# A change to a kernel

A Trainium2 kernel in Tile. Each change is traced through the code before it is run; then its result is given, and at the end why.

## The inputs

The reference program's inputs, by name, type and shape:

~~~text
x: float32 [16, 128, 256]
ctx_2048: float32 [16, 128, 256]
L0_attn_Wq: float32 [256, 2048]
L0_attn_bq: float32 [2048]
L0_attn_Wcmp: float32 [256, 1]
L0_attn_bcmp: float32 [1]
L0_attn_Wk: float32 [256, 128]
L0_attn_bk: float32 [128]
L0_attn_Wv: float32 [256, 128]
L0_attn_bv: float32 [128]
L0_attn_Wlk: float32 [256, 2048]
L0_attn_blk: float32 [2048]
L0_attn_Wlv: float32 [256, 2048]
L0_attn_blv: float32 [2048]
L0_attn_qn_w: float32 [128]
L0_attn_kn_w: float32 [128]
L0_attn_Wo: float32 [2048, 256]
L0_attn_bo: float32 [256]
L0_xattn_Wq: float32 [256, 256]
L0_xattn_bq: float32 [256]
L0_xattn_Wkv: float32 [256, 512]
L0_xattn_bkv: float32 [512]
L0_xattn_Wp: float32 [256, 256]
L0_xattn_bp: float32 [256]
L0_ffn_w_gate_up: float32 [2048, 256]
L0_ffn_w_down: float32 [256, 1024]
L1_attn_Wq: float32 [256, 256]
L1_attn_Wk: float32 [256, 256]
L1_attn_Wv: float32 [256, 256]
L1_attn_Wo: float32 [256, 256]
L1_xattn_context_lens: int32 [1]
L1_xattn_Wq: float32 [256, 256]
L1_xattn_bq: float32 [256]
L1_xattn_gq: float32 [256]
L1_xattn_Wk: float32 [256, 256]
L1_xattn_bk: float32 [256]
L1_xattn_gk: float32 [256]
L1_xattn_Wv: float32 [256, 256]
L1_xattn_bv: float32 [256]
L1_xattn_Wk_img: float32 [256, 256]
L1_xattn_bk_img: float32 [256]
L1_xattn_gk_img: float32 [256]
L1_xattn_Wv_img: float32 [256, 256]
L1_xattn_bv_img: float32 [256]
L1_xattn_Wo: float32 [256, 256]
L1_xattn_bo: float32 [256]
L1_ffn_gate_w: float32 [16, 256]
L1_ffn_w1: float32 [16, 352, 256]
L1_ffn_w2: float32 [16, 256, 176]
L1_ffn_shared_w1: float32 [704, 256]
L1_ffn_shared_w2: float32 [256, 352]
~~~

## The kernel

This version passes the check below. Parts that the changes do not touch are left out, as marked.

~~~python
import math
from contextlib import ExitStack
import numpy as np
import concourse.bass as bass
import concourse.tile as tile
from concourse import mybir
from concourse._compat import with_exitstack
from concourse.masks import make_identity
F32 = mybir.dt.float32
BF16 = mybir.dt.bfloat16
U8 = mybir.dt.uint8
U16 = mybir.dt.uint16
# ... lines 13 to 15 left out
PSUM = bass.MemoryType.PSUM
P = 128
HID = 256
NB = 16
NT = NB * P
NG = 4
G = 512
# ... lines 23 to 30 left out
def decoder(ctx: ExitStack, tc: tile.TileContext, w: dict, out: bass.AP):
    nc = tc.nc
    const = ctx.enter_context(tc.tile_pool(name="const", bufs=1))
# ... lines 34 to 38 left out
    xs = [const.tile([P, HID], F32, name=f"x{t}") for t in range(NB)]
# ... lines 40 to 55 left out
    def load_w(pool, name, engine=None):
# ... lines 57 to 59 left out
        (engine or nc.sync).dma_start(out=t, in_=ap.rearrange("(k p) n -> p k n", p=P))
# ... lines 61 to 67 left out
    def rsqrt(dst, src, scale, eps):
        nc.scalar.activation(dst, src, AF.Ln, bias=eps, scale=scale)
        nc.scalar.activation(dst, dst, AF.Exp, scale=-0.5)
    def norm(g, last=False):
        mv = stat.tile([P, 4, 2], F32, tag="ln_mv", name="ln_mv")
        for i in range(4):
            st = stat.tile([P, 6], F32, tag="ln_st", name="ln_st")
            nc.vector.bn_stats(out=st, in_=xs[4 * g + i])
# ... lines 76 to 78 left out
        for i in range(4):
            t = 4 * g + i
            nc.vector.tensor_scalar(
                xs[t], xs[t], mv[:, i, 0:1], rstd[:, i : i + 1], ALU.subtract, ALU.mult
            )
            if last:
                nc.sync.dma_start(out=out[t * P : (t + 1) * P, :], in_=xs[t])
    def norm_T(g, k, psum, tag):
        pt = psum.tile([P, 4, P], F32, tag=tag, name="ln_pt")
        for i in range(4):
            nc.tensor.transpose(pt[:, i, :], xs[4 * g + i][:, k * P : (k + 1) * P], ident)
        nc.scalar.copy(xT[g][:, k, :], pt.rearrange("p a b -> p (a b)"))
    pair_mv = {}
    def norm_pair_stats(t):
        if t % 2 == 0:
            pair_mv[t // 2] = stat.tile([P, 2, 2], F32, tag="np_mv", name="np_mv")
        st = stat.tile([P, 6], F32, tag="ln_st", name="ln_st")
        nc.vector.bn_stats(out=st, in_=xs[t])
        nc.vector.bn_aggr(out=pair_mv[t // 2][:, t % 2, :], in_=st)
    def norm_pair(q):
        mv = pair_mv.pop(q)
        rstd = stat.tile([P, 2], F32, tag="np_rstd", name="np_rstd")
        nc.gpsimd.tensor_scalar(rstd, mv[:, :, 1], 1.0, 1e-5, ALU.mult, ALU.add)
        nc.gpsimd.tensor_tensor(rstd, rstd, mhalf, ALU.pow)
        shift = stat.tile([P, 2], F32, tag="np_shift", name="np_shift")
        nc.gpsimd.tensor_scalar(shift, mv[:, :, 0], -1.0, 0.0, ALU.mult, ALU.add)
        nc.gpsimd.tensor_tensor(shift, shift, rstd, ALU.mult)
        for i in range(2):
            x = xs[2 * q + i]
            nc.gpsimd.tensor_scalar(x, x, rstd[:, i : i + 1], shift[:, i : i + 1], ALU.mult, ALU.add)
    def norm_pair_T(q, psum, tag):
        pt = psum.tile([P, 2, 2, P], F32, tag=tag, name="ln_pt")
        for k in range(2):
            for i in range(2):
                nc.tensor.transpose(pt[:, k, i, :], xs[2 * q + i][:, k * P : (k + 1) * P], ident)
        return pt
    def norm_pair_xT(q, pt):
        at = slice((q % 2) * 2 * P, (q % 2) * 2 * P + 2 * P)
# ... lines 117 to 122 left out
    NH, D = 16, 128
    NC4 = P // 4
    NK = NC4 + P
    with ExitStack() as ph:
        pool = ph.enter_context(tc.tile_pool(name="l0a", bufs=1))
        wk = ph.enter_context(tc.tile_pool(name="l0a_k", bufs=2))
        ps = ph.enter_context(tc.tile_pool(name="l0a_ps", bufs=2, space=PSUM))
        wcmp = pool.tile([P, 2, 1], F32, name="wcmp")
        nc.sync.dma_start(out=wcmp, in_=w["L0_attn_Wcmp"].rearrange("(k p) n -> p k n", p=P))
        rope_t = pool.tile([P, 4, 32], F32, name="rope_t")
        nc.sync.dma_start(out=rope_t, in_=w["rope"])
        bcmp = load_row(pool, w["L0_attn_bcmp"], "bcmp")
        bk_c = load_row(pool, w["L0_attn_bk"], "bk_c")
        bv_c = load_row(pool, w["L0_attn_bv"], "bv_c")
        qn = load_row(pool, w["L0_attn_qn_w"], "qn")
        kn = load_row(pool, w["L0_attn_kn_w"], "kn")
        wts, bias = {}, {}
        for hg in range(4):
            cols = slice(hg * G, (hg + 1) * G)
            for nm in ("Wlk", "Wq", "Wlv"):
                t = wts[nm, hg] = pool.tile([P, 2, G], F32, name=f"{nm}_{hg}")
                nc.sync.dma_start(
                    out=t, in_=w[f"L0_attn_{nm}"].rearrange("(k p) n -> p k n", p=P)[:, :, cols]
                )
            for nm in ("blk", "bq"):
                bias[nm, hg] = load_row(pool, w[f"L0_attn_{nm}"][cols], f"{nm}_{hg}")
            if hg == 0:
                wk_c = load_w(pool, "L0_attn_Wk")
                wv_c = load_w(pool, "L0_attn_Wv")
            t = wts["Wo", hg] = pool.tile([P, 4, HID], F32, name=f"Wo_{hg}")
            nc.sync.dma_start(out=t, in_=w["L0_attn_Wo"][cols, :].rearrange("(h p) n -> p h n", p=P))
        blv = pool.tile([P, NH], F32, name="blv")
        nc.gpsimd.dma_start(out=blv, in_=w["L0_attn_blv"].rearrange("(h p) -> p h", p=P))
        bo = load_row(pool, w["L0_attn_bo"], "bo0")
        for t in range(NB):
            nc.sync.dma_start(out=xs[t], in_=w["x"][t * P : (t + 1) * P, :])
        mask = pool.tile([P, 2, NK], BF16, name="mask")
        nc.gpsimd.memset(mask, 0.0)
        for h in range(2):
            for cols, base, step in ((slice(0, NC4), -3, -4), (slice(NC4, NK), 0, -1)):
                nc.gpsimd.affine_select(
                    out=mask[:, h, cols],
                    in_=mask[:, h, cols],
                    compare_op=ALU.is_ge,
                    fill=NEG,
                    base=base,
                    pattern=[[step, cols.stop - cols.start]],
                    channel_multiplier=1,
                )
        gains = pool.tile([P, 64], F32, name="gains")
        nc.vector.tensor_tensor(gains, qn[:, 64:128], kn[:, 64:128], ALU.mult)
        def rope_tables(gain, at, scale, name):
            a = pool.tile([P, 2, 32], F32, name=f"{name}_a")
            b = pool.tile([P, 2, 32], F32, name=f"{name}_b")
            cos, sin = rope_t[:, at, :], rope_t[:, at + 1, :]
            for o, s, wt, k in (
                (a[:, 0, :], cos, gain[:, 0:32], scale),
                (a[:, 1, :], sin, gain[:, 0:32], scale),
                (b[:, 0, :], sin, gain[:, 32:64], -scale),
                (b[:, 1, :], cos, gain[:, 32:64], scale),
            ):
                nc.vector.scalar_tensor_tensor(o, s, k, wt, ALU.mult, ALU.mult)
            return a, b
        nc.vector.tensor_scalar_mul(gains, gains, 1.0 / math.sqrt(D))
        rope_q = rope_tables(qn, 0, 1.0, "rq")
        rope_k = rope_tables(kn, 0, 1.0 / math.sqrt(D), "rk")
        rope_c = rope_tables(kn, 2, 1.0 / math.sqrt(D), "rc")
        def rope(dst, y, tables):
            a, b = tables
            nh = y.shape[1]
            ta = wk.tile([P, 4, 2, 32], F32, tag="rope_a", name="rope_a")
            tb = wk.tile([P, 4, 2, 32], F32, tag="rope_b", name="rope_b")
            ta, tb = ta[:, :nh], tb[:, :nh]
            nc.vector.tensor_tensor(ta, bc(y[:, :, 0:32], 2, 2), bc(a, 1, nh), ALU.mult)
            nc.gpsimd.tensor_tensor(tb, bc(y[:, :, 32:64], 2, 2), bc(b, 1, nh), ALU.mult)
            nc.vector.tensor_tensor(
                dst[:, :, 0:64],
                ta.rearrange("p h a b -> p h (a b)"),
                tb.rearrange("p h a b -> p h (a b)"),
                ALU.add,
            )
        entT = pool.tile([P, 2, NB * NC4], F32, name="entT")
# ... lines 205 to 213 stand in the diff
                nc.tensor.matmul(
                    pl.rearrange("p c r -> p (c r)"), lhsT=wcmp_b[:, k, :], rhs=xT[g][:, k, :], start=k == 0, stop=k == 1
                )
            lg = wk.tile([P, P, 4], F32, tag="big0", name="lg", bufs=1)
            nc.vector.tensor_scalar(lg, pl, bcmp, None, ALU.add)
            return lg
        def entry_weights(lg):
            mx = wk.tile([P, P], F32, tag="mx0", name="mx0", bufs=1)
            nc.vector.tensor_reduce(mx, lg, AX.X, ALU.max)
            nc.vector.tensor_tensor(lg, lg, bc(mx, 2, 4), ALU.subtract)
            nc.scalar.activation(lg, lg, AF.Exp)
            nc.vector.tensor_reduce(mx, lg, AX.X, ALU.add)
            nc.vector.reciprocal(mx, mx)
            nc.vector.tensor_tensor(lg, lg, bc(mx, 2, 4), ALU.mult)
        def entry_sums(g, lg, k):
            we = wk.tile([P, P, 4], F32, tag="big1", name="we", bufs=1)
            nc.gpsimd.tensor_tensor(we, lg, xT[g][:, k, :].rearrange("p (c r) -> p c r", r=4), ALU.mult)
            nc.vector.tensor_reduce(entT[:, k, g * P : (g + 1) * P], we, AX.X, ALU.add)
        def entry_keys(g):
            pk = ps.tile([P, D], F32, tag="proj", name="pk")
            for k in range(2):
                nc.tensor.matmul(
                    pk, lhsT=entT[:, k, g * P : (g + 1) * P], rhs=wk_c[:, k, :], start=k == 0, stop=k == 1
                )
            ck = wk.tile([P, 1, D], F32, tag="ck", name="ck", bufs=1)
            nc.vector.tensor_tensor(ck[:, 0, :], pk, bk_c, ALU.add)
            sq = wk.tile([P, D], F32, tag="cksq", name="cksq", bufs=1)
            ss = stat.tile([P, 1], F32, tag="ckss", name="ckss")
            nc.scalar.activation(sq, ck[:, 0, :], AF.Square, accum_out=ss)
            rs = stat.tile([P, 1], F32, tag="ckrs", name="ckrs")
            rsqrt(rs, ss, 1.0 / D, eps6)
            nc.vector.tensor_scalar(ck, ck, rs, None, ALU.mult)
            rope(ck, ck, rope_c)
            nc.vector.tensor_tensor(ck[:, 0, 64:128], ck[:, 0, 64:128], gains, ALU.mult)
            return ck
        def entry_keysT(g, ck):
            pt = ps.tile([P, P], F32, tag="tp", name="pt0")
            nc.tensor.transpose(pt, ck[:, 0, :], ident)
            nc.scalar.copy(ckT[:, g * P : (g + 1) * P], pt)
        def entry_values(b):
            pv = ps.tile([P, D], F32, tag="tp", name="pv0")
            for k in range(2):
                ent = wk.tile([P, 4, NC4], F32, tag="ent", name="ent")
                nc.gpsimd.tensor_copy(ent, bc(entT[:, k, b * NC4 : (b + 1) * NC4], 1, 4))
# ... lines 258 to 266 stand in the diff
                nc.tensor.matmul(
                    pp.rearrange("p h d -> p (h d)"), lhsT=xTt(b, k), rhs=wts[nm, hg][:, k, :], start=k == 0, stop=k == 1
                )
            return pp
        def normed(b, hg, st, nm, bn, n):
            pp = project(b, hg, nm)
            t = st[nm] = wk.tile([P, 4, D], F32, tag=f"raw_{nm}", name=f"raw_{nm}")
            nc.vector.tensor_tensor(t, pp, bias[bn, hg].rearrange("p (h d) -> p h d", h=4), ALU.add)
            sq = wk.tile([P, 4, D], F32, tag="sq", name="sq")
            nc.scalar.activation(sq, t, AF.Square)
            nc.vector.tensor_reduce(st["ss"][:, n, :], sq, AX.X, ALU.add)
            rope(t, t, (rope_k, rope_q)[n])
            if n == 0:
                nc.gpsimd.tensor_tensor(t[:, :, 64:128], t[:, :, 64:128], bc(gains, 1, 4), ALU.mult)
        def norms(st):
            rs = st["rs"] = stat.tile([P, 2, 4], F32, tag="rms_rs", name="rms_rs")
            rsqrt(rs, st["ss"], 1.0 / D, eps6)
            nc.gpsimd.tensor_tensor(st["Wlk"], st["Wlk"], bc(rs[:, 0, :], 2, D), ALU.mult)
        def values(b, hg, st):
            pp = project(b, hg, "Wlv")
            t = st["Wlv"] = wk.tile([P, 4, D], F32, tag="raw_Wlv", name="raw_Wlv", bufs=3)
            nc.scalar.copy(t, pp)
        def transposed(b, st):
            kT = st["kT"] = wk.tile([P, 4, NK], F32, tag="kT", name="kT")
            nc.gpsimd.tensor_copy(kT[:, :, 0:NC4], bc(ckT[:, b * NC4 : (b + 1) * NC4], 1, 4))
            qT = st["qT"] = wk.tile([P, 4, P], F32, tag="qT", name="qT")
            for nm, dst in (("Wlk", kT[:, :, NC4:NK]), ("Wq", qT)):
                pt = ps.tile([P, 4, P], F32, tag="tp", name="tp_qk")
                for h in range(4):
                    nc.tensor.transpose(pt[:, h, :], st[nm][:, h, :], ident)
                nc.scalar.copy(dst, pt)
        def scores(st):
            sc = ps.tile([P, 2, G], F32, tag="sc", name="sc", bufs=1)
            for j in range(2):
                nc.tensor.matmul(
                    sc[:, j, 0 : 2 * NK], lhsT=ident16, rhs=mask.rearrange("p a b -> p (a b)"), start=True, stop=False
                )
                for h in range(2):
                    nc.tensor.matmul(
                        sc[:, j, h * NK : (h + 1) * NK],
                        lhsT=st["qT"][:, 2 * j + h, :],
                        rhs=st["kT"][:, 2 * j + h, :],
                        start=False,
                        stop=h == 1,
                    )
            by_head = sc[:, :, 0 : 2 * NK].rearrange("p j (h k) -> p j h k", h=2)
            rq = st["rs"][:, 1, :]
            pair = rq.rearrange("p (j h) -> p j h", j=2)
            cs = wk.tile([P, 4, NC4], F32, tag="csc", name="csc")
            nc.vector.tensor_tensor(
                cs.rearrange("p (j h) k -> p j h k", j=2), by_head[:, :, :, 0:NC4], bc(pair, 3, NC4), ALU.mult
            )
            nm = stat.tile([P, 4], F32, tag="lm", name="lm")
            nc.vector.tensor_reduce(
                nm.rearrange("p (j h) -> p j h", j=2), by_head[:, :, :, NC4:NK], AX.X, ALU.max, negate=True
            )
            nc.vector.tensor_tensor(nm, nm, rq, ALU.mult)
            sums = stat.tile([P, 2, 4], F32, tag="sums", name="sums")
            pls = st["pls"] = wk.tile([P, 4, P], F32, tag="pls", name="pls")
            for h in range(4):
                nc.scalar.activation(
                    pls[:, h, :],
                    by_head[:, h // 2, h % 2, NC4:NK],
                    AF.Exp,
                    bias=nm[:, h : h + 1],
                    scale=rq[:, h : h + 1],
                    accum_out=sums[:, 1, h : h + 1],
                )
            t8 = stat.tile([P, 4, 8], F32, tag="t8", name="t8")
            rep = wk.tile([P, 4, NC4], F32, tag="crep", name="crep")
            for h in range(4):
                nc.vector.max(out=t8[:, h, :], in_=cs[:, h, :])
                nc.vector.match_replace(
                    out=rep[:, h, :], in_to_replace=t8[:, h, :], in_values=cs[:, h, :], imm_value=-3e38
                )
            m = stat.tile([P, 4], F32, tag="cm", name="cm")
            nc.vector.tensor_scalar_max(m, t8[:, :, 0], NEG * 1e-15)
            nc.vector.tensor_tensor(cs, cs, bc(m, 2, NC4), ALU.subtract)
            nc.scalar.activation(cs, cs, AF.Exp)
            pcs = st["pcs"] = wk.tile([P, 4, NC4], F32, tag="pcs", name="pcs")
            nc.vector.scalar_tensor_tensor(pcs, rep, -2e38, cs, ALU.is_lt, ALU.mult)
            nc.vector.tensor_reduce(sums[:, 0, :], pcs, AX.X, ALU.add)
            nc.vector.tensor_scalar_max(sums, sums, 1e-9)
            nc.vector.reciprocal(sums, sums)
            nc.gpsimd.tensor_tensor(pls, pls, bc(sums[:, 1, :], 2, P), ALU.mult)
            nc.gpsimd.tensor_tensor(pcs, pcs, bc(sums[:, 0, :], 2, NC4), ALU.mult)
        def weightsT(st):
            pt = ps.tile([P, 4, P], F32, tag="tp", name="tp_p")
            for h in range(4):
                nc.tensor.transpose(pt[:, h, :], st["pls"][:, h, :], ident)
            st["plT"] = wk.tile([P, 4, P], F32, tag="plT", name="plT")
            nc.scalar.copy(st["plT"], pt)
            pt = ps.tile([P, P], F32, tag="tp", name="tp_c")
            nc.tensor.transpose(pt, st["pcs"].rearrange("p h c -> p (h c)"), ident)
# ... lines 361 to 393 stand in the diff
        states, cks = {}, {}
        def at(n):
            return (*steps[n], states[n]) if 0 <= n < len(steps) else None
        with tc.manual_schedule(engines={mybir.EngineType.PE}):
            lgs = {0: entry_logits(0)}
            entry_weights(lgs[0])
            for k in range(2):
                entry_sums(0, lgs[0], k)
            for n in range(len(steps) + 6):
                if n < len(steps):
                    states[n] = {"ss": stat.tile([P, 2, 4], F32, tag="rms_ss", name="rms_ss")}
                new, before, third, fourth = (at(n - i) for i in range(4))
                if new:
                    normed(*new, "Wlk", "blk", 0)
                if fourth:
                    contexts(fourth[0], fourth[2])
                if n == 1:
                    cks[0] = entry_keys(0)
                    normed(*new, "Wq", "bq", 1)
                    norms(new[2])
                    values(*new)
                    entry_keysT(0, cks.pop(0))
                if before:
                    transposed(before[0], before[2])
                if new and n != 1:
                    normed(*new, "Wq", "bq", 1)
                    norms(new[2])
                if fourth:
                    output(*fourth)
                if n == 6:
                    output_bias()
                if before:
                    scores(before[2])
                if third:
                    weightsT(third[2])
                if new and n != 1:
                    values(*new)
                if n % 4 == 1 and n // 4 < NB:
                    entry_values(n // 4)
                g, r = (n + 10) // 16, (n + 10) % 16
                if 1 <= g < NG:
                    if r == 0:
                        lgs[g] = entry_logits(g)
                    elif r == 1:
                        entry_weights(lgs[g])
                    elif r in (2, 3):
                        entry_sums(g, lgs[g], r - 2)
                    elif r == 4:
                        cks[g] = entry_keys(g)
                    elif r == 6:
                        entry_keysT(g, cks.pop(g))
                if n - 5 >= 0 and (n - 5) % 16 == 15:
                    layernorm((n - 5) // 16, ps, "tp")
                states.pop(n - 3, None)
    with ExitStack() as ph:
        pool = ph.enter_context(tc.tile_pool(name="l0x", bufs=1))
        kT = pool.tile([P, 8, NT], BF16, name="kT")
        vq = pool.tile([P, NB, HID], BF16, name="vq")
        sv = pool.tile([P, 2], F32, name="sv")
        rows3 = pool.tile([P, 16, 64], BF16, name="rows3")
        qT = [pool.tile([P, 8, P], BF16, name=f"qT{i}") for i in range(4)]
        def query_proj(t, psum, tag):
            pq = psum.tile([P, 16, 16], F32, tag=tag, name="pq")
            for k in range(2):
                nc.tensor.matmul(
                    pq.rearrange("p h d -> p (h d)"), lhsT=xTt(t, k), rhs=wq[:, k, :], start=k == 0, stop=k == 1
                )
            return pq
        def query_max(t, pq, wk):
            a = wk.tile([P, 16, 16], F32, tag="qa", name="qa", bufs=1)
            nc.vector.tensor_tensor(a, pq, bq.rearrange("p (h d) -> p h d", h=16), ALU.add)
            qs[t] = stat.tile([P, 16], F32, tag="qs", name="qs")
            nc.vector.tensor_reduce(qs[t], a, AX.X, ALU.max, apply_absolute_value=True)
            return a
        def query_scale(t):
            nc.gpsimd.tensor_scalar(qs[t], qs[t], 0.25 / 127.0, 1e-8, ALU.mult, ALU.max)
        def query_inverse(t):
            r = stat.tile([P, 16], F32, tag="qr", name="qr")
            nc.vector.reciprocal(r, qs[t])
            return r
        def query_round(a, r):
            nc.gpsimd.tensor_tensor(a, a, bc(r, 2, 16), ALU.mult)
            nc.gpsimd.tensor_scalar(a, a, 0.25, ROUND, ALU.mult, ALU.add)
            nc.gpsimd.tensor_scalar(
                rows3[:, :, 0:48].rearrange("p h (r d) -> p h r d", r=3), bc(a, 2, 3), 1.0, -ROUND, ALU.mult, ALU.add
# ... lines 479 to 482 left out
        with tc.tile_pool(name="l0x_1", bufs=1) as p1, tc.tile_pool(name="l0x_p0", bufs=2, space=PSUM) as ps0:
# ... lines 484 to 496 left out
            def values_of(g):
                cols = slice(g * G, (g + 1) * G)
                for c in range(2):
                    pv = ps0.tile([P, G], F32, tag="pv", name="pv")
                    for k in range(2):
                        nc.tensor.matmul(
                            pv, lhsT=wkv[:, k, HID + c * P : HID + (c + 1) * P], rhs=ctxT[:, k, cols], start=k == 0, stop=k == 1
                        )
                    nc.scalar.activation(vT[:, c, cols], pv, AF.Identity, bias=bv[:, c : c + 1])
                nc.vector.tensor_reduce(svs[:, :, g], vT[:, :, cols], AX.X, ALU.max, apply_absolute_value=True)
            def quantise_values():
# ... lines 508 to 511 left out
                for c in range(2):
                    nc.vector.tensor_scalar(vT[:, c], vT[:, c], rv[:, c : c + 1], ROUND, ALU.mult, ALU.add)
# ... lines 514 to 528 left out
            def key_scale(t):
                pk = ps0.tile([P, 16, 16], F32, tag="pk", name="pk")
                for k in range(2):
                    nc.tensor.matmul(
                        pk.rearrange("p h d -> p (h d)"),
                        lhsT=ctxT[:, k, t * P : (t + 1) * P],
                        rhs=wkv[:, k, 0:HID],
# ... lines 536 to 539 left out
                nc.vector.tensor_tensor(a, pk, bkv[:, 0:HID].rearrange("p (h d) -> p h d", h=16), ALU.add)
# ... lines 541 to 547 left out
            def key_round(t):
                nc.vector.tensor_scalar(ka[t], ka[t], ROUND, ROUND, ALU.add, ALU.subtract)
                nc.gpsimd.tensor_tensor(k3[t % 3][:, :, 0, :], ka.pop(t), bc(ksc.pop(t), 2, 16), ALU.mult)
# ... lines 551 to 581 left out
        wp4 = pool.tile([P, 4, HID], F32, name="wp4")
        nc.gpsimd.memset(wp4, 0.0)
        for h in range(16):
            at = slice(16 * (h % 8), 16 * (h % 8) + 16)
# ... lines 586 to 591 left out
        wk = ph.enter_context(tc.tile_pool(name="l0x_k", bufs=2))
        ps = ph.enter_context(tc.tile_pool(name="l0x_ps", bufs=1, space=PSUM))
# ... lines 594 to 598 left out
        def scores(gp, i, u, half, st):
            t = 2 * gp + u
            s = [ps.tile([P, 2, G], F32, tag="s", name="s", bufs=3) for _ in range(2)]
            for c in range(2):
                at = (2 * half + c) * G
                for hh in range(2):
                    r = slice(64 * hh, 64 * hh + 64)
# ... lines 606 to 619 left out
        def exponent(st):
            st["nm"] = stat.tile([P, 2], F32, tag="snl", name="snl")
            nc.scalar.activation(st["nm"], st["mx"][:, 1, :], AF.Identity, bias=ln255, scale=-1.0)
# ... lines 623 to 631 left out
            at = wk.tile([P, 8, P], U16, tag="at", name="at", bufs=4)
# ... lines 633 to 675 left out
        def add_output(t, py):
            nc.vector.tensor_tensor(xs[t], xs[t], py, ALU.add)
# ... lines 678 to 694 left out
        def ffn_gate(q, i, n, tag="misc"):
# ... lines 696 to 698 left out
            at = slice((q % 2) * 2 * P, (q % 2) * 2 * P + 2 * P)
# ... lines 700 to 714 left out
        def ffn_out(q, th, gu):
            pp = ffn_ps.pop(q)
            nc.scalar.activation(th, pp[:, 0], AF.Tanh, scale=0.5)
            nc.scalar.copy(gu, pp)
        def ffn_sigmoid(th):
            nc.scalar.activation(th, th, AF.Copy, bias=0.5, scale=0.5)
# ... lines 721 to 740 left out
        def due(at, engine):
            for f, args in put_off.pop((at, engine), []):
# ... lines 743 to 756 left out
        def divided(gp, at):
            pt = sums_T([rbs.pop((gp, u)) for u in range(2)])
            later(at + 1, "DVE", divide, gp, pt)
        pys = {}
        def put_out(gp, js, at):
            if 0 in js:
                pys[gp] = ps.tile([P, 2, HID], F32, tag="misc", name="py")
# ... lines 764 to 779 left out
        def ffn_put_out(q, js, at, tag="misc"):
# ... lines 781 to 836 left out
        with tc.manual_schedule(engines=set(ordered)):
            for n in range(len(steps) + 9):
                now = steps[n] if n < len(steps) else None
                if now is not None:
                    if n % 16 == 0:
                        group(n // 16)
                    if n < NB:
                        nc.gpsimd.tensor_tensor(xs[n], xs[n], bp, ALU.add)
# ... lines 845 to 849 left out
                for part in range(2):
# ... lines 851 to 861 left out
                    for hh in range(2):
                        q = n - 3 if (n - 3) % 2 == 1 else n - 4
                        turn = (2 * (n - q) + part, hh)
                        if 0 <= q < len(steps) and turn in turns:
# ... lines 866 to 870 left out
                            if turn == (9, 1):
                                aTs.pop((gp, i))
                                if i % 4 == 3:
                                    later(
# ... lines 875 to 878 left out
                                        os.pop((gp, i // 4)).rearrange("p h (u q) -> p h u q", u=2),
# ... lines 880 to 908 left out
                states.pop(n - 2, None)
# ... lines 910 to 922 left out
    NE, IE, IS = 16, 176, 352
# ... lines 924 to 926 left out
    rk = ctx.enter_context(tc.tile_pool(name="l1r", bufs=2))
# ... lines 928 to 930 left out
    def moe_load():
# ... lines 932 to 935 left out
        wsd = moe_w["sd"] = moe.tile([P, 3, HID], F32, name="wsd")
        nc.sync.dma_start(out=wsd[:, 0:2, :], in_=w["L1_ffn_shared_w2T"][0 : 2 * P].rearrange("(k p) n -> p k n", p=P))
        nc.sync.dma_start(out=wsd[0 : IS - 2 * P, 2, :], in_=w["L1_ffn_shared_w2T"][2 * P : IS])
    def route(t, psum, tag):
# ... lines 940 to 953 left out
        rep = rk.tile([P, NE + 2], F32, tag="rrep", name="rrep")
        nc.vector.match_replace(out=rep, in_to_replace=t8, in_values=pr, imm_value=-2.0)
        cmb = cmbs[t] = rk.tile([P, NE], F32, tag="cmb", name="cmb")
        nc.vector.scalar_tensor_tensor(cmb, rep[:, 0:NE], -1.5, pr[:, 0:NE], ALU.is_lt, ALU.mult)
    def route_T(t, psum, tag):
        pt = psum.tile([NE, P], F32, tag=tag, name="pt_r")
        nc.tensor.transpose(pt, cmbs.pop(t), ident)
# ... lines 961 to 967 left out
        for at in range(0, P, rows):
# ... lines 969 to 979 left out
    def places(pool, d, name):
        n = 32 // d
        m = pool.tile([P, HID // d, n, d], F32, name=name)
# ... lines 983 to 1042 left out
    def attend_weights(pool, name, d):
        n = 32 // d
        t = pool.tile([P, 2, HID], F32, name=f"z_{name}")
# ... lines 1046 to 1051 left out
    def attend_output(psum, t, oTs, wz):
        py = psum.tile([P, HID], F32, tag="misc", name="py", bufs=1)
        for c, oT in enumerate(oTs):
            nc.tensor.matmul(py, lhsT=oT, rhs=wz[:, c, :], start=c == 0, stop=c == 1)
        nc.vector.tensor_tensor(xs[t], xs[t], py, ALU.add)
# ... lines 1057 to 1062 left out
    def cross_load():
# ... lines 1064 to 1070 left out
        cross_w["bo"] = load_row(xpool, w["L1_xattn_bo"], "bo1")
# ... lines 1072 to 1078 left out
    with ExitStack() as ph:
        pool = ph.enter_context(tc.tile_pool(name="l1a", bufs=1))
        wk = ph.enter_context(tc.tile_pool(name="l1a_k", bufs=2))
        ps = ph.enter_context(tc.tile_pool(name="l1a_ps", bufs=1, space=PSUM))
# ... lines 1083 to 1097 left out
        def project_a(g, n, c):
# ... lines 1099 to 1104 left out
            nc.scalar.activation(t, pp, AF.Copy, scale=1.0 / math.sqrt(D1) if n == 0 else 1.0)
        def values_a(t):
            pp = ps.tile([P, HID], F32, tag="misc", name="proj_v")
            for k in range(2):
                nc.tensor.matmul(pp, lhsT=xTt(t, k), rhs=wv[:, k, :], start=k == 0, stop=k == 1)
            v = wk.tile([P, HID], F32, tag="v", name="v")
            nc.scalar.copy(v, pp)
            vs[t] = wk.tile([P, HID // D1, 4, D1], F32, tag="vz", name="vz", bufs=3)
# ... lines 1113 to 1115 left out
        with tc.manual_schedule(engines={mybir.EngineType.PE}):
# ... lines 1117 to 1120 left out
            for n in range(len(steps) + 16):
# ... lines 1122 to 1126 left out
                if n < len(steps):
                    t, c, e = steps[n]
                    cols = slice((t % 4) * P, (t % 4 + 1) * P)
                    if e == 0:
                        kzs[c] = masked_keys(wk, qkT[t // 4, 1, c][:, cols], own1)
                    blocks = [slice(32 * i, 32 * i + 32) for i in (2 * e, 2 * e + 1)]
# ... lines 1133 to 1135 left out
                if 0 <= n - 3 < len(steps):
                    t, c, e = steps[n - 3]
                    if e == 1:
                        attend_context([prTs.pop(n - 4), prTs.pop(n - 3)], vs[t], ones1, o2[:, c], 16 * c)
                        oTs[t, c] = attend_divide(wk, o2[:, c])
                if 0 <= n - 2 < len(steps):
                    prTs[n - 2] = attend_transpose(wk, ps, prs.pop(n - 2))
# ... lines 1143 to 1147 left out
                elif r == 3 and 0 <= t - 1 < NB:
                    attend_output(ps, t - 1, [oTs.pop((t - 1, c)) for c in range(2)], wz)
# ... lines 1150 to 1153 left out
    with ExitStack() as ph:
        moe_late = ctx.enter_context(tc.tile_pool(name="l1d", bufs=1))
        moe_w["d"] = load_w(moe_late, "L1_ffn_w2T")
        wk = ph.enter_context(tc.tile_pool(name="l1x_k", bufs=2))
        ps = ph.enter_context(tc.tile_pool(name="l1x_ps", bufs=1, space=PSUM))
        for t in range(NB):
            nc.gpsimd.tensor_tensor(xs[t], xs[t], cross_w["bo"], ALU.add)
# ... lines 1161 to 1166 left out
        def normed(t, n, tag="misc", bufs=1):
            bias, gain = cross_w["rows"][n]
            pp = ps.tile([P, HID], F32, tag=tag, name="proj", bufs=bufs)
            for k in range(2):
                nc.tensor.matmul(pp, lhsT=lhs(t, n)(k), rhs=cross_w["qk"][n][:, k, :], start=k == 0, stop=k == 1)
            a = flat[t, n] = wk.tile([P, HID], F32, tag=f"na{n}", name=f"na{n}", bufs=3)
            nc.vector.tensor_tensor(a, pp, bias, ALU.add)
            sq = wk.tile([P, HID], F32, tag="nsq", name="nsq")
# ... lines 1175 to 1177 left out
            rsqrt(rs, ss, 1.0 / HID, eps6)
            nc.vector.scalar_tensor_tensor(a, a, rs, gain, ALU.mult, ALU.mult)
        def normedT(t, n):
            a = flat.pop((t, n))
# ... lines 1182 to 1189 left out
        def values_x(t, tag="misc", bufs=1):
            pp = ps.tile([P, HID], F32, tag=tag, name="proj_v", bufs=bufs)
            for k in range(2):
                nc.tensor.matmul(pp, lhsT=ctxt[t][:, k, :], rhs=cross_w["v"][:, k, :], start=k == 0, stop=k == 1)
            v = wk.tile([P, HID], F32, tag="v", name="v")
            nc.vector.tensor_tensor(v, pp, cross_w["bv"], ALU.add)
            vs[t] = wk.tile([P, HID // D2, 2, D2], F32, tag="vz", name="vz", bufs=5)
# ... lines 1197 to 1199 left out
        with tc.manual_schedule(engines={mybir.EngineType.PE}):
# ... lines 1201 to 1208 left out
            for n in range(len(steps) + 14):
                if n < len(steps):
# ... lines 1211 to 1213 left out
                    blocks = [slice(64 * b, 64 * b + 64) for b in range(2)]
                    prs[n] = attend_scores(wk, ps, cols[t, 0][:, c, :], kzs.pop((t, c)), blocks, None)
# ... lines 1216 to 1218 left out
                if r == 1 and 0 <= t - 2 < NB:
                    attend_output(ps, t - 2, [oTs.pop((t - 2, c)) for c in range(2)], cross_w["z"])
                    if (t - 2) % 4 == 3:
                        norm((t - 2) // 4)
                if 0 <= n - 3 < len(steps):
                    u, c = steps[n - 3]
                    attend_context([prTs.pop(n - 3)], vs[u], cross_w["ones"], o2[:, c], 8 * c)
                    oTs[u, c] = attend_divide(wk, o2[:, c])
                if 0 <= n - 2 < len(steps):
                    prTs[n - 2] = attend_transpose(wk, ps, prs.pop(n - 2))
# ... lines 1229 to 1242 left out
    with ExitStack() as ph:
        wk = ph.enter_context(tc.tile_pool(name="l1f_k", bufs=2))
        ps = ph.enter_context(tc.tile_pool(name="l1f_ps", bufs=2, space=PSUM))
# ... lines 1246 to 1267 left out
        for g in range(NG):
# ... lines 1269 to 1274 left out
            for i in range(NI):
                at = slice(i * P, (i + 1) * P)
# ... lines 1277 to 1284 left out
            for i4 in range(4):
                t = 4 * g + i4
                py = ps.tile([P, HID], F32, tag="py", name="py")
# ... lines 1288 to 1291 left out
                nc.vector.tensor_tensor(xs[t], xs[t], py, ALU.add)
# ... lines 1293 to 1305 left out
def kernel(**inputs):
# ... lines 1307 to 1309 left out
    x = a["x"].reshape(NT, HID)
# ... lines 1311 to 1314 left out
    arrays["ctxT"] = a["ctx_2048"].reshape(NT, HID).T
    arrays["L0_xattn_bv2"] = a["L0_xattn_bkv"][HID:].reshape(2, P).T
    arrays["L0_ffn_gu"] = a["L0_ffn_w_gate_up"].T
    arrays["L0_ffn_d"] = a["L0_ffn_w_down"].T
    for n in ("Wq", "Wk", "Wv", "Wo"):
# ... lines 1320 to 1322 left out
    arrays["L1_ffn_w1g"] = w1[:, :half].reshape(-1, HID).T
    arrays["L1_ffn_w1u"] = w1[:, half:].reshape(-1, HID).T
    arrays["L1_ffn_w2T"] = a["L1_ffn_w2"].transpose(0, 2, 1).reshape(-1, HID)
# ... lines 1326 to 1334 left out
    out = nc.dram_tensor("out", (NT, HID), F32, kind="ExternalOutput").ap()
# ... lines 1336 to 1338 left out
    return r.results[0]["out"].reshape(NB, P, HID)
~~~

## The check

Each version is built for the chip and then run in the instruction-level simulator with its race detector on. The run must end, and the outputs must be finite and agree with the reference within bounds. A version can fail by a data race, a semaphore race, a deadlock, NaN or inf, wrong values, a read of memory that it has not written, or a refusal by the build. The simulator fills memory that was never written with NaN and refuses most reads of bytes that still belong to an earlier tile. Tile gives a tile its slot at its first write; tiles of one tag take their slots in the order in which the code first writes them, while other ready work may be reordered; a deadlock over slots is found when the kernel is built. The race detector takes semaphore waits and drains, with what follows from them, as order. Queue order serves between TensorE's matmuls and transposes, except in the row-tile case below; on another engine it does not order a compute instruction's write after an earlier compute instruction's read, whatever the distance. It also counts as data races, when nothing orders them, two engines on one PSUM bank and 32-partition quadrant, reads included; two matmuls from different row tiles of one tiling mode into one bank and quadrant; and two Pool instructions in which different Q7 cores both read or both write the same 16 partitions, the cores being counted from each operand's start partition. A wait on an engine's compute instruction covers its earlier compute instructions. Most reads of SBUF or PSUM bytes last written under another tensor's name are refused, padding included.

## Change 1, to the kernel above

~~~diff
--- before.py
+++ after.py
@@ -205,9 +205,9 @@
         ckT = pool.tile([P, NB * NC4], F32, name="ckT")
         wcmp_b = pool.tile([P, 2, P], F32, name="wcmp_b")
         nc.vector.tensor_copy(wcmp_b, wcmp.to_broadcast([P, 2, P]))
-        cvz = [pool.tile([P, 4, D], F32, name=f"cvz{n}") for n in range(3)]
-        for t in cvz:
-            nc.gpsimd.memset(t, 0.0)
+        cvs = {}
+        acc = ps.tile([P, 2, 2, 2, P], F32, name="acc", bufs=1)
+        pm, po = acc[:, :, 0], acc[:, 1, 1].rearrange("p j q -> p (j q)")
         def entry_logits(g):
             pl = ps.tile([P, NC4 * 4, 4], F32, tag="proj", name="pl")
             for k in range(2):
@@ -258,9 +258,8 @@
                 nc.tensor.matmul(
                     pv, lhsT=ent.rearrange("p a b -> p (a b)"), rhs=wv_c[:, k, :], start=k == 0, stop=k == 1
                 )
-            for h in range(4):
-                r = slice(NC4 * h, NC4 * h + NC4)
-                nc.vector.tensor_tensor(cvz[b % 3][r, h, :], pv[r], bv_c[r], ALU.add)
+            cv = cvs[b] = wk.tile([P, D], F32, tag="cv", name="cv", bufs=3)
+            nc.vector.tensor_tensor(cv, pv, bv_c, ALU.add)
         def project(b, hg, nm):
             pp = ps.tile([P, 4, D], F32, tag="proj", name="proj")
             for k in range(2):
@@ -361,33 +360,31 @@
             st["pcT"] = wk.tile([P, P], F32, tag="pcT", name="pcT")
             nc.vector.tensor_copy(st["pcT"], pt)
         def contexts(b, st):
-            pm = ps.tile([P, 4, P], F32, tag="pm", name="pm", bufs=1)
-            for h in range(4):
-                nc.tensor.matmul(pm[:, h, :], lhsT=st["Wlv"][:, h, :], rhs=st["plT"][:, h, :], start=True, stop=False)
-                nc.tensor.matmul(pm[:, h, :], lhsT=cvz[b % 3][:, h, :], rhs=st["pcT"], start=False, stop=True)
+            for j in range(2):
+                heads = (2 * j, 2 * j + 1)
+                for h in heads:
+                    nc.tensor.matmul(pm[:, h % 2, j], lhsT=st["Wlv"][:, h, :], rhs=st["plT"][:, h, :], start=True, stop=False)
+                for h in heads:
+                    r = slice(NC4 * h, NC4 * h + NC4)
+                    nc.tensor.matmul(pm[:, h % 2, j], lhsT=cvs[b][r, :], rhs=st["pcT"][r, :], start=False, stop=True)
             st["mT"] = wk.tile([P, 4, P], F32, tag="mT", name="mT")
-            nc.scalar.activation(st["mT"], pm, AF.Copy, scale=0.5)
-        outs = {}
+            nc.scalar.activation(st["mT"].rearrange("p (j b) q -> p b j q", b=2), pm, AF.Copy, scale=0.5)
         def output(b, hg, st):
-            if hg == 0:
-                outs[b] = ps.tile([P, HID], F32, tag="po", name="po", bufs=1)
             for h in range(4):
                 nc.tensor.matmul(
-                    outs[b],
+                    po,
                     lhsT=st["mT"][:, h, :],
                     rhs=wts["Wo", hg][:, h, :],
-                    start=hg == 0 and h == 0,
-                    stop=hg == 3 and h == 3,
-                )
-            if hg == 3:
-                nc.vector.tensor_tensor(xs[b], xs[b], outs.pop(b), ALU.add)
+                    start=h == 0,
+                    stop=h == 3,
+                )
+            nc.vector.tensor_tensor(xs[b], xs[b], po, ALU.add)
         def output_bias():
-            pb = ps.tile([P, HID], F32, tag="po", name="pb", bufs=1)
             for h in range(NH):
                 rep = wk.tile([P, P], F32, tag="blv_b", name="blv_b")
                 nc.gpsimd.tensor_copy(rep, blv[:, h : h + 1].to_broadcast([P, P]))
-                nc.tensor.matmul(pb, lhsT=rep, rhs=wts["Wo", h // 4][:, h % 4, :], start=h == 0, stop=h == NH - 1)
-            nc.vector.scalar_tensor_tensor(bo, pb, 0.5, bo, ALU.mult, ALU.add)
+                nc.tensor.matmul(po, lhsT=rep, rhs=wts["Wo", h // 4][:, h % 4, :], start=h == 0, stop=h == NH - 1)
+            nc.vector.scalar_tensor_tensor(bo, po, 0.5, bo, ALU.mult, ALU.add)
             for t in range(NB):
                 nc.gpsimd.tensor_tensor(xs[t], xs[t], bo, ALU.add)
         steps = [(b, hg) for b in range(NB) for hg in range(4)]
~~~

### Trace

1. The hunks, in order.
- Hunk 1: `cvz` and its GpSimd memsets go. New PSUM tile `acc` [P,2,2,2,P] F32, bufs=1, with views `pm = acc[:, :, 0]` and `po = acc[:, 1, 1]`.
- Hunk 2: four adds into `cvz` become one add into `cv` [P,D], tag "cv", bufs=3.
- Hunk 3a: `contexts` writes `pm[:, h % 2, j]`; two `start=True` matmuls, then two 32-row matmuls on `cvs[b][r, :]` and `pcT[r, :]`. The copy to `mT` is rearranged. Tag "pm" goes.
- Hunk 3b: `output` uses `po` with one group per `hg`, added to `xs[b]` every step. Tag "po" goes.
- Hunk 3c: `output_bias` accumulates in `po`.

2. PSUM layout. `acc` holds 2·2·2·128·4 = 4096 bytes per partition, two banks (call them A and B). Index 1 picks the bank, index 2 the 1 KiB half, index 3 the 512-byte block.
- `pm[:, b, j]`: bank b, bytes j·512 to j·512+511.
- `po`: bank B, bytes 1024 to 2047, 256 columns = HID.
- Bank count: proj 2, tp 2, sc 2, acc 2 = 8. Before: pm 1 + po 1 in place of acc. The total is unchanged.
Each matmul output (128 or 256 columns) lies in one bank.

3. Written-bits in `contexts`. The Trainium skill, "PSUM — Partial Sum Buffer", states that a first matmul clears the bits, not the data, of the whole bank on the quadrants it writes, and that a later matmul adds where the bit is set.
- j=0: h=0 starts in A block 0, h=1 starts in B block 0. Each clears its own bank only. Then h=0 adds in A block 0 and h=1 in B block 0, both with bits set.
- j=1: h=2 starts in A block 1 and clears A's bits; head 0 is complete and its data stays. h=3 does the same in B. Then the adds find bits set.
Does a start in B break an open `po` group? `output` now has `start=h == 0, stop=h == 3` within one call, and `output_bias` runs its 16 matmuls in one call. Both sit under `tc.manual_schedule(engines={mybir.EngineType.PE})`, and all write one tile. No `contexts` matmul is written between the start and stop of a `po` group. In reverse, the start of `output` clears B's bits after both `pm` groups have stopped.

4. Values. The old product was `cvz[:, h, :]` against all of `pcT`, with only rows 32h..32h+31 nonzero. The new one contracts rows r alone: `cv[r]` = `pv[r] + bv_c[r]`, the same numbers. The whole-tile add writes all 128 partitions of `cv`, so no memset is needed. For `mT`: `"p (j b) q -> p b j q"` maps head 2j+b to [b, j], and `pm[:, h % 2, j]` holds head 2j + h%2. The copy reads 4 blocks, all written in that call, and never touches A's unwritten upper half. The four partial adds into `xs[b]` sum to the old single add. The last, for b=15, is at n−3=63, n=66; `layernorm(3)` runs at n−5=63, n=68, after it. For group 0: last output n=18, layernorm n=20.

5. Slots of "cv". `entry_values(b)` runs at n=4b+1. `contexts` for b runs at n=4b+3..4b+6. `cv[b+1]` is written at 4b+5, `cv[b+2]` at 4b+9. Two are live at most, against three slots. `cvs[0]` exists at n=1, before the first `contexts` at n=3. No slot cycle arises. SBUF: `cvz` freed 6 KiB, `cv` takes 1.5 KiB.

6. Operand legality. `cvs[b][r, :]` and `pcT[r, :]` both start at partition 0, 32, 64 or 96 with 32 rows; the output starts at partition 0 with 128 columns. The Trainium skill, "TensorE: Matmul & The Clock Gate", gives row positions 0/32/64/96 taken from the operands' start partitions, and reports a measured four-way row packing at K=32. The DVE add reads one PSUM input and one SBUF input. All operands are F32. No refusal follows from the printed lines.

7. Engines on bank B. ScalarE reads `pm` (A and B), TensorE writes `po`, VectorE reads `po`. These are different bytes in one bank of one tile. Tile serializes pairs of two engines on the same bank within one tensor, and all three views belong to `acc`. So the `output` matmuls wait on the copy (they also need `mT`), the add waits on the matmuls, and the next `contexts` waits on the add and the copy. Each wait points backward in program order.

8. Row tiles into one bank, within one call. PE order: full A, full B, row 0 → A, row 32 → B, full A, full B, row 64 → A, row 96 → B. Neighbouring row tiles go to different banks. But bank A gets row tile 0 (h=0) and row tile 64 (h=2), and bank B gets row tiles 32 and 96. All four write 128 output partitions, so every quadrant. Both are in the same 32-row tiling mode. What orders h=0's row matmul before h=2's?
- Between them stand row 32 → B, `pm[:, 0, 1]` full and `pm[:, 1, 1]` full, all TensorE.
- The check states that queue order serves between TensorE instructions except across row tiles, and counts two matmuls from different row tiles of one mode into one bank and quadrant as a race.
- Tile gives two TensorE instructions queue order only and adds no semaphore; the two write different bytes (block 0 against block 1).

9. Could the full-array matmuls in between supply order by chaining? Row 0 → full A → row 64 are each pairs of different tiling modes, where queue order counts. A full 128-row matmul occupies every row group, so it cannot overlap the row 0 matmul, and row 64 cannot start ahead of it. The PSUM page states that matmuls start and complete in program order. The rule on row tiles concerns tiles running side by side in the array. The full matmul h=2 writes the very bytes the row 64 matmul then adds onto, and it follows row 0 in bank A. Taken as chained order, the pair is closed: row 0 before full, full before row 64. The check lists "what follows from them" for semaphore waits and drains; whether queue edges chain through a mode change is not stated there, and the Trainium skill does not say.

10. Could a semaphore close it instead? The j=1 matmuls wait on `Wlv`, `plT`, `cv`, `pcT`, produced before this call's first matmul, and on the previous step's readers of `acc`. None of these covers the row 0 matmul of this call. So step 9 is the only order within a call. Across calls, h=2 of one step and h=0 of the next are separated by the ScalarE copy, which waits on the last matmul and which the next `contexts` waits on.

11. Weighing. Space, values, slots, bits and cross-engine bank use all close. The riskiest access is `lhsT=cvs[b][r, :]` for h=2 into bank A after h=0, first at n=3. The lines that close it are the two full-array `start=True` matmuls of j=1, which stand between every pair of row tiles sharing a bank, while adjacent row tiles use different banks through `h % 2`. If the detector does not chain through them, a row-tile race is reported at n=3. The forecast is a pass, with that race as the main risk.

Verdict before the run: it passes the check (chance of passing: 60 in 100).

### Result

The version failed with a data race.

~~~text
PsumBankConflict: PSUM bank conflict (core 0): PE WRITE(acc_233) and the earlier PE WRITE(acc_233) both use PSUM bank 0, partitions 0-31, and nothing orders them: the earlier instruction is PE instruction #67 and engine PE is only synchronized with PE instructions through #60. PSUM collision: two Tensor Engine matmuls from different row tiles (stationary operands at SBUF partitions 0 and 64, tiling mode 32x128) write the same PSUM bank quadrant (partitions 0-127 and 0-127) without ordering. The PE array runs different row tiles of one tiling mode concurrently; on trn2 this is NRT error 1004 (PSUM_COLLISION) at 4 or more fp32 columns per matmul and silently wrong sums at 1-2 columns.
Prior Instruction I-531 :  PE Matmult wait:S[DVE_49]>=81 out=[dt.float32@acc_233_set:[[1024, 128], [1, 128]]] in=[dt.float32@pcT_507_set:[[128, 32], [1, 128]], dt.float32@cv_410_set:[[128, 32], [1, 128]]] start_tensor_calc=False stop_tensor_calc=True tile_size=(32, 128) tile_position=(0, 0) 
Current Instruction I-535 :  PE Matmult out=[dt.float32@acc_233_set+128:[[1024, 128], [1, 128]]] in=[dt.float32@pcT_507_set+8192:[[128, 32], [1, 128]], dt.float32@cv_410_set+8192:[[128, 32], [1, 128]]] start_tensor_calc=False stop_tensor_calc=True tile_size=(32, 128) tile_position=(64, 0) 
~~~

## Trying a fix

Step 8 found it: I-531 (`tile_position=(0, 0)`, head 0) and I-535 (`tile_position=(64, 0)`, head 2) write bank 0 of `acc_233`, with PE synchronized only through #60, short of #67. A repair can be a semaphore path between the pairs; a copy per pair supplies one.

~~~diff
--- before.py
+++ after.py
@@ -361,4 +361,5 @@
             nc.vector.tensor_copy(st["pcT"], pt)
         def contexts(b, st):
+            st["mT"] = wk.tile([P, 4, P], F32, tag="mT", name="mT")
             for j in range(2):
                 heads = (2 * j, 2 * j + 1)
@@ -368,6 +369,5 @@
                     r = slice(NC4 * h, NC4 * h + NC4)
                     nc.tensor.matmul(pm[:, h % 2, j], lhsT=cvs[b][r, :], rhs=st["pcT"][r, :], start=False, stop=True)
-            st["mT"] = wk.tile([P, 4, P], F32, tag="mT", name="mT")
-            nc.scalar.activation(st["mT"].rearrange("p (j b) q -> p b j q", b=2), pm, AF.Copy, scale=0.5)
+                nc.scalar.activation(st["mT"][:, 2 * j : 2 * j + 2, :], pm[:, :, j], AF.Copy, scale=0.5)
         def output(b, hg, st):
             for h in range(4):
~~~

The first copy reads both banks after the matmuls of rows 0 and 32; the `start=True` matmuls of j=1 write those banks, so Tile makes them wait on ScalarE, which covers both row tiles. The second copy does the same for the next call. Space and values stay as they were. The risk is that the wait rests on bank-level tracking, since the two pairs share no bytes; step 7 already leans on it. A pass is likely. Chance of passing: 83 in 100.

The patched version passed the check.

The run confirms that one ScalarE copy per pair of heads gives the detector an order between rows 0 and 64 and between rows 32 and 96; the patched version was not run on a chip. The patch cures the fault and keeps the 32-row matmuls and `acc`. It gives up running the full-array matmuls of j=1 before the copy of j=0, and uses two copies per call where one stood.

## Why change 1 failed

The check's rule decides: two matmuls from different row tiles of one tiling mode into one bank and quadrant need a semaphore wait or a drain between them, and queue order does not serve, even with full-array matmuls in between. The same slip stands in the other bank, where heads 1 and 3 use rows 32 and 96. Before the change each `cvz` matmul contracted all 128 rows, so `contexts` had no row tiles.

The Trainium skill, "PSUM — Partial Sum Buffer", confirms such collisions on trn2. Whether two full-array matmuls in between prevent the overlap is not settled, so harm on a chip is unsettled too.

The trace in hindsight. Step 8 found the exact pair and the rule. Step 9 then closed it: "Taken as chained order, the pair is closed: row 0 before full, full before row 64." This assumed that queue order carries through a full-array matmul. The step itself admitted that this is not stated, yet step 11 named those matmuls as what closes the access.

The claim that a full matmul "cannot overlap the row 0 matmul" does not follow from the program order that the step cites. Starting and completing in program order does not exclude overlap.

Step 10 had already shown that no semaphore covers head 0's matmul within the call. The check excludes queue order across row tiles with no exception for distance, so step 11 should have forecast a data race in place of a pass. Step 10 also observed that a ScalarE copy separates one call from the next; the patched version puts the same kind of separation between the two pairs of one call.

To carry over. When a change slices matmul operands into row tiles, list for each PSUM bank and quadrant the operand start partitions of the matmuls that write it with no semaphore wait or drain covering the earlier one. More than one in the same tiling mode is reported as a race, even with full-array matmuls in between.
